# Splitting the outer product of the second convolution step between the GpSimd and Vector engines in the kernel's opening phase

A Trainium2 kernel in raw Bass, reviewed for correctness before it was run.

## The reference

~~~python
import numpy as np
import jax
import jax.numpy as jnp
def _softmax(x, axis=-1):
    return jax.nn.softmax(x, axis=axis)
def _gelu(x):
    return jax.nn.gelu(x, approximate=True)
def _silu(x):
    return jax.nn.silu(x)
def _sigmoid(x):
    return jax.nn.sigmoid(x)
def _layernorm(x, axis=-1, eps=1e-05):
    m = jnp.mean(x, axis=axis, keepdims=True)
    v = jnp.var(x, axis=axis, keepdims=True)
    return (x - m) / jnp.sqrt(v + eps)
def _scatter_add(tgt, idx, src, axis=0):
    return tgt.at[idx].add(src)
def _segment_sum(src, seg, n):
    return jax.ops.segment_sum(src, seg, n)
kernel_name = 'mk_xattn_ffn_d1_seqx_r4_fa3e8d'
def setup_inputs(seed: int=0):
    np.random.seed(seed)
    _w = jnp.asarray
    def _rec_inputs():
        import jax
        import jax.numpy as jnp
        _rk = jax.random.key(seed)
        x = -0.0002928 + 1 * jax.random.normal(jax.random.fold_in(_rk, 1), (8, 256, 512), jnp.float32)
        _lenS = 256 - jax.random.randint(jax.random.fold_in(_rk, 7), (8,), 0, max(1, 256 // 4) + 1, jnp.int32)
        _lenS2 = 256 - jax.random.randint(jax.random.fold_in(_rk, 8), (8,), 0, max(1, 256 // 4) + 1, jnp.int32)
        fside_S2_0 = -0.00337071 + 1.01897 * jax.random.normal(jax.random.fold_in(_rk, 11), (256,), jnp.float32)
        _ctx_2048P = jax.random.normal(jax.random.fold_in(_rk, 12), (8, 16, 512), jnp.float32)
        _ctx_2048c = jax.random.dirichlet(jax.random.fold_in(_rk, 512), 0.3 * jnp.ones((16,), jnp.float32), (8, 256))
        _ctx_2048t = jnp.einsum('bsk,bkd->bsd', _ctx_2048c, _ctx_2048P)
        _ctx_2048t = _ctx_2048t * jax.lax.rsqrt(jnp.mean(jnp.square(_ctx_2048t)) + 1e-12) * 0.953939
        ctx_2048 = 0.000675642 + 1.00031 * (_ctx_2048t + 0.3 * jax.random.normal(jax.random.fold_in(_rk, 612), (8, 256, 512), jnp.float32))
        return (x, fside_S2_0, ctx_2048)
    x, fside_S2_0, ctx_2048 = _rec_inputs()
    def _L0_xattn_setup():
        import jax, jax.numpy as jnp
        import numpy as np
        key = jax.random.key(seed)
        ks = jax.random.split(key, 5)
        B, D, L, NH = (2, 256, 512, 8)
        H = D // NH
        return {'v': jax.random.normal(ks[0], (B, D, L), jnp.float32), 'k': jax.random.normal(ks[1], (H, L), jnp.float32) * 0.1, 'bias': jax.random.normal(ks[2], (D,), jnp.float32), 'x1': jax.random.normal(ks[3], (B, D, L), jnp.float32), 'x2': jax.random.normal(ks[4], (B, D, L), jnp.float32), 'num_heads': NH}
    _L0_xattn_all = _L0_xattn_setup()
    _L0_xattn_in = {k: v for k, v in _L0_xattn_all.items() if k in ('k',)}
    del _L0_xattn_all
    def _L0_ffn_setup():
        import jax, jax.numpy as jnp
        import numpy as np
        HIDDEN = 512
        N_EXPERTS = 8
        N_SHARED = 2
        TOP_K = 2
        MOE_FF = 352
        SHARED_FF = N_SHARED * MOE_FF
        SCALE = 2.5
        BATCH, SEQ = (2, 256)
        key = jax.random.key(seed)
        ks = jax.random.split(key, 8)
        s = 0.02
        return {'hidden_states': jax.random.normal(ks[0], (BATCH, SEQ, HIDDEN), jnp.float32), 'gate_w': jax.random.normal(ks[1], (N_EXPERTS, HIDDEN), jnp.float32) * s, 'shared_wg': jax.random.normal(ks[2], (SHARED_FF, HIDDEN), jnp.float32) * s, 'shared_wu': jax.random.normal(ks[3], (SHARED_FF, HIDDEN), jnp.float32) * s, 'shared_wd': jax.random.normal(ks[4], (HIDDEN, SHARED_FF), jnp.float32) * s, 'exp_wg': jax.random.normal(ks[5], (N_EXPERTS, MOE_FF, HIDDEN), jnp.float32) * s, 'exp_wu': jax.random.normal(ks[6], (N_EXPERTS, MOE_FF, HIDDEN), jnp.float32) * s, 'exp_wd': jax.random.normal(ks[7], (N_EXPERTS, HIDDEN, MOE_FF), jnp.float32) * s}
    _L0_ffn_all = _L0_ffn_setup()
    _L0_ffn_in = {k: v for k, v in _L0_ffn_all.items() if k in ('gate_w', 'shared_wg', 'shared_wu', 'shared_wd', 'exp_wg', 'exp_wu', 'exp_wd')}
    del _L0_ffn_all
    return {'x': x, 'fside_S2_0': fside_S2_0, 'ctx_2048': ctx_2048, 'L0_xattn_k': _L0_xattn_in['k'], 'L0_ffn_gate_w': _L0_ffn_in['gate_w'], 'L0_ffn_shared_wg': _L0_ffn_in['shared_wg'], 'L0_ffn_shared_wu': _L0_ffn_in['shared_wu'], 'L0_ffn_shared_wd': _L0_ffn_in['shared_wd'], 'L0_ffn_exp_wg': _L0_ffn_in['exp_wg'], 'L0_ffn_exp_wu': _L0_ffn_in['exp_wu'], 'L0_ffn_exp_wd': _L0_ffn_in['exp_wd']}
def reference(x, fside_S2_0, ctx_2048, L0_xattn_k, L0_ffn_gate_w, L0_ffn_shared_wg, L0_ffn_shared_wu, L0_ffn_shared_wd, L0_ffn_exp_wg, L0_ffn_exp_wu, L0_ffn_exp_wd):
    import jax
    import jax.numpy as jnp
    def _L0_xattn_ref(v, k, bias, x1, x2, num_heads):
        import jax, jax.numpy as jnp
        import numpy as np
        B, D, L = v.shape
        H = D // num_heads
        fft_size = 2 * L
        vr = v.reshape(B, H, num_heads, L)
        x1r = x1.reshape(B, H, num_heads, L)
        x2r = x2.reshape(B, H, num_heads, L)
        kv = vr[:, :, :, None, :] * x2r[:, :, None, :, :]
        k_f = jnp.fft.rfft(k.astype(jnp.float32), n=fft_size)
        y = jnp.fft.irfft(jnp.fft.rfft(kv, n=fft_size) * k_f[None, :, None, None, :], n=fft_size)[..., :L]
        skip = bias.astype(jnp.float32).reshape(H, num_heads)[None, :, :, None, None]
        y = y + kv * skip
        out = jnp.einsum('bhijl,bhil->bhjl', y, x1r)
        return out.reshape(B, D, L)
    def _L0_ffn_ref(hidden_states, gate_w, shared_wg, shared_wu, shared_wd, exp_wg, exp_wu, exp_wd):
        import jax, jax.numpy as jnp
        import numpy as np
        HIDDEN = 512
        N_EXPERTS = 8
        N_SHARED = 2
        TOP_K = 2
        MOE_FF = 352
        SHARED_FF = N_SHARED * MOE_FF
        SCALE = 2.5
        BATCH, SEQ = (2, 256)
        B, S, D = hidden_states.shape
        T = B * S
        xf = hidden_states.reshape(T, D)
        scores = jax.nn.sigmoid(xf @ gate_w.T)
        topk_w, topk_idx = jax.lax.top_k(scores, TOP_K)
        topk_w = topk_w / (topk_w.sum(axis=-1, keepdims=True) + 1e-20)
        topk_w = topk_w * SCALE
        shared_out = jax.nn.silu(xf @ shared_wg.T) * (xf @ shared_wu.T) @ shared_wd.T
        h = jax.nn.silu(jnp.einsum('td,efd->etf', xf, exp_wg)) * jnp.einsum('td,efd->etf', xf, exp_wu)
        all_out = jnp.einsum('etf,edf->etd', h, exp_wd)
        picked = all_out[topk_idx, jnp.arange(T)[:, None]]
        routed_out = (topk_w[..., None] * picked).sum(axis=1)
        return (shared_out + routed_out).reshape(B, S, D)
    x = x + _L0_xattn_ref(_layernorm(x, axis=-1), L0_xattn_k, fside_S2_0, ctx_2048, ctx_2048, 8)
    x = x + _L0_ffn_ref(_layernorm(x, axis=-1), L0_ffn_gate_w, L0_ffn_shared_wg, L0_ffn_shared_wu, L0_ffn_shared_wd, L0_ffn_exp_wg, L0_ffn_exp_wu, L0_ffn_exp_wd)
    return x
_drawn_inputs = setup_inputs
def setup_inputs(seed=0):
    import zlib
    import numpy as np
    out = dict(_drawn_inputs(seed))
    spreads = {}
    factors = {'L0_ffn_gate_w': 5.244,
     'L0_ffn_shared_wg': 5.792,
     'L0_ffn_shared_wu': 5.672,
     'L0_ffn_shared_wd': 5.672,
     'L0_ffn_exp_wg': 4.618,
     'L0_ffn_exp_wu': 4.499,
     'L0_ffn_exp_wd': 4.514}
    for name, (base, spread) in spreads.items():
        noise = np.random.default_rng([zlib.crc32(name.encode()), seed]).standard_normal(out[name].shape)
        drawn = base * np.exp(spread * noise) if base else spread * noise
        out[name] = jnp.asarray(drawn.astype(out[name].dtype))
    for name, factor in factors.items():
        out[name] = (out[name] * factor).astype(out[name].dtype)
    return out
~~~

## The kernel before

This version passed the check below.

Parts that the change does not touch are left out, as marked.

~~~python
from contextlib import ExitStack
import concourse.bass as bass
from concourse import mybir
ALU = mybir.AluOpType
ACT = mybir.ActivationFunctionType
AX_X = mybir.AxisListType.X
F32 = mybir.dt.float32
F16 = mybir.dt.float16
I32 = mybir.dt.int32
U32 = mybir.dt.uint32
P = 128
B, S, L = 8, 256, 512
NH = 8
H = S // NH
LB = L // P
HG = 8
G = H // HG
RG = HG * NH
TG = B * RG
Q = TG // P
T = B * S
COLS = B * NH * NH
E = 8
FF = 352
FK = -(-FF // P)
SFF = 704
SM = -(-SFF // P)
HALF = SFF % P
SH_GU = LB * 2 * SFF
SH_W = SH_GU + SM * L
SH_PIECE = 1024
SH_PIECES = -(-SH_W // SH_PIECE)
EX_W = 2 * LB * FF + FK * L
EX_PARTS = 4
EX_PIECE = EX_W // EX_PARTS
TILES = 2 * T // P + E - 1
TURNED_LAST = 2
EROWS = T + P
TROWS = E * EROWS + P
ROW_W = 2 * L + 16
SLOT = slice(L, L + 2)
RING = 4
FRONT = 2 * RING
EPS = 1e-5
ROUTE_SCALE = 2.5
WS = 256.0
SLOTS = -(-TILES // RING) * RING
CONST_W = 4 * P + 20 + SLOTS + Q + 1
KREV = L + P
SPLITS = 3
DVE_LOWS = (0, 1, 3, 5, 6, 7, 8, 9, 11) + tuple(range(2 * HG - 2, H, 2))
DOWN_AT = SM
WARM = 20
def xattn_moe(nc, x, ctx, ctx_hidden, skip, krev, gate_w, shared_w, expert_w, consts, table0, zeros, out):
    split_filters = nc.dram_tensor("split_filters", [H, 2 * KREV], F16).ap()
# ... lines 56 to 60 left out
    pair_words = nc.dram_tensor("pair_rows", [TROWS, ROW_W // 2], I32).ap()
    pair_rows = pair_words.bitcast(F16)
    with ExitStack() as stack:
        def sb(name, shape, dt):
            return stack.enter_context(nc.sbuf_tensor(name, shape, dt))
        def sem(name):
            return stack.enter_context(nc.semaphore(name))
        ps = stack.enter_context(nc.psum_tensor("banks", [P, 8, 512], F32))
        arena = sb("arena", [P, E * EX_W], F32)
        place = [0]
        def carve(words):
            place[0] += words
            return arena[:, place[0] - words:place[0]]
        kv = [carve(LB * COLS) for _ in range(2)]
        kvh = [carve(LB * COLS // 2).bitcast(F16) for _ in range(SPLITS)]
        kvl = [carve(LB * COLS // 2).bitcast(F16) for _ in range(SPLITS)]
        prod = carve(LB * COLS)
        vT = [carve(LB * TG) for _ in range(2)]
        cT = [carve(LB * TG) for _ in range(2)]
        filt_raw = carve(L).bitcast(F16)
        filt = [carve(L).bitcast(F16) for _ in range(2)]
# ... lines 82 to 185 left out
        whole = (FK - 1) * P
        hm_tail = slice(FK * P - FF + whole, FK * P)
        warm_ready = sem("warm_ready")
        halves_set = sem("halves_set")
        const_in = sem("const_in")
        small_const_in = sem("small_const_in")
        masks_in = sem("masks_in")
        small_in = sem("small_in")
        x_in = [sem(f"x_in{g}") for g in range(G)]
        ctx_in = [sem(f"ctx_in{g}") for g in range(G)]
        cT_in = [sem(f"cT_in{g}") for g in range(G)]
        first_x_in = [sem(f"first_x_in{i}") for i in range(2)]
        first_filt_in = sem("first_filt_in")
        first_filt_high = sem("first_filt_high")
        first_var = sem("first_var")
        first_rstd = sem("first_rstd")
        first_shift = sem("first_shift")
        first_kv = sem("first_kv")
        filt_all_in = sem("filt_all_in")
        filt_split_l = sem("filt_split_l")
        filt_stored = sem("filt_stored")
        filt_in = sem("filt_in")
        filt_ready = sem("filt_ready")
        filt_split_h = sem("filt_split_h")
        shared_in = [sem(f"shared_in{i}") for i in range(SH_PIECES)]
        stage_in = [sem(f"stage_in{i}") for i in range(RING)]
        early_in = {e: [sem(f"early_in{e}{c}") for c in range(EX_PARTS)] for e in early}
        init_done = sem("init_done")
        base_stored = sem("base_stored")
        rows_sent = sem("rows_sent")
        pads_sent = sem("pads_sent")
        slots_moved = sem("slots_moved")
        ids_in = [sem(f"ids_in{i}") for i in range(RING)]
        rows_in = [sem(f"rows_in{i}") for i in range(RING)]
        hidden_in = [sem(f"hidden_in{i}") for i in range(2)]
        added = [sem(f"added{i}") for i in range(2)]
        last_added = sem("last_added")
        kv_ready = sem("kv_ready")
        kvh_ready = sem("kvh_ready")
        kvl_by_dve = sem("kvl_by_dve")
# ... lines 226 to 231 left out
        tokT_ready = sem("tokT_ready")
        tokT_done = sem("tokT_done")
        skipsum_ready = sem("skipsum_ready")
        skip_done = sem("skip_done")
# ... lines 236 to 278 left out
        GATE, UP = bank[4], bank[5]
        def turns_of(name, g):
            if name == "prep":
                for q in range(Q):
                    yield tokT_done, Q * g + q + 1
            elif name == "skip":
                for q in range(Q):
# ... lines 286 to 305 left out
        def turn_bank(name, g, k):
            n = sum(len(list(turns_of(*w))) for w in turn_order[:turn_order.index((name, g))])
            return bank[6 + (n + k) % 2]
        first_bank = bank[4:4 + Q]
        turned_bank = bank[5]
        def tile_bank(slot, half):
# ... lines 312 to 314 left out
        def first_rows(half, b2):
            q = slice(2 * half, 2 * half + 2)
            return (x_tok[0][b2 * RG:(b2 + 1) * RG, q, :],
                    x_rows[0].rearrange("(q t) r l -> t r q l", t=2)[b2][:, q, :])
# ... lines 319 to 322 left out
        def low_done(s, n=LB - 1):
# ... lines 324 to 326 left out
            return kvl_by_pool, LB * (s - on_dve) + n + 1
        def by_tile(v, q):
            c = COLS // Q
            return v.rearrange("p (a t) -> p a t", t=COLS)[:, :, q * c:(q + 1) * c]
        def heads(v):
            return v.rearrange("p (a r) -> p a r", r=RG)
        def gate_up_part(t, at, m):
# ... lines 334 to 356 left out
        def _(sp):
# ... lines 358 to 367 left out
            def load_hidden(g):
                sp.dma_start(cT[g % 2], ctx_hidden[g]).then_inc(cT_in[g], 16)
            def store(dst, src, done):
                for b2 in range(2):
# ... lines 372 to 408 left out
            sp.dma_start(con[:, 0:P], consts[:, 0:P]).then_inc(const_in, 16)
            sp.dma_start(cT[0], ctx_hidden[0]).then_inc(cT_in[0], 16)
            sp.dma_start(con[:, P:4 * P], consts[:, P:4 * P]).then_inc(masks_in, 16)
            sp.wait_ge(filt_split_l, 1)
# ... lines 413 to 559 left out
        def _(pool):
            def outer(s, tiles=None):
                g, h = divmod(s, HG)
                v = heads(vT[g % 2])[:, :, h * NH:(h + 1) * NH]
                c = heads(cT[g % 2])[:, :, h * NH:(h + 1) * NH]
                shape = [P, B, NH, NH]
                if s >= 2:
                    pool.wait_ge(*low_done(s - 2))
                for lb in range(LB):
                    a = slice(lb * B, (lb + 1) * B)
                    nc.gpsimd.tensor_tensor(
                        kv[s % 2][:, lb * COLS:(lb + 1) * COLS].rearrange("p (b j i) -> p b j i", i=NH, j=NH),
                        v[:, a, None, :].to_broadcast(shape), c[:, a, :, None].to_broadcast(shape),
                        ALU.mult).then_inc(kv_ready, 1)
            def second_outer(q):
                pool.wait_ge(tokT_done, q + 1)
                pairs_of = B // Q
                to = by_tile(kv[1], q).rearrange("p a (b j i) -> p a b j i", i=NH, j=NH)
                shape = [P, LB, NH, NH]
                for b in range(pairs_of):
                    a = slice(pairs_of * q + b, None, B)
                    v, c = (heads(t)[:, a, NH:2 * NH] for t in (vT[0], cT[0]))
                    last = nc.gpsimd.tensor_tensor(to[:, :, b], v[:, :, None, :].to_broadcast(shape),
                                                   c[:, :, :, None].to_broadcast(shape), ALU.mult)
                last.then_inc(kv_ready, 1)
            def first_inverse_root(half):
                q = slice(2 * half, 2 * half + 2)
                pool.wait_ge(first_var, half + 1)
                nc.gpsimd.tensor_tensor(rstd[:, q], var_eps[:, q], minus_half[:, q], ALU.pow).then_inc(first_rstd, 1)
            def low_parts(s):
                if s not in DVE_LOWS:
                    pool.wait_ge(kvh_ready, s + Q)
                    for lb in range(LB):
                        c = slice(lb * COLS, (lb + 1) * COLS)
                        nc.gpsimd.tensor_tensor(kvl[s % SPLITS][:, c], kv[s % 2][:, c], kvh[s % SPLITS][:, c],
                                                ALU.subtract).then_inc(kvl_by_pool, 1)
            def inverse_root(n):
                pool.wait_ge(var_ready, n)
                nc.gpsimd.tensor_tensor(rstd[:], var_eps[:], minus_half[:], ALU.pow).then_inc(rstd_ready, 1)
            def place(q, k):
                return bass.IndirectOffsetOnAxis(ap=row[:, q, k:k + 1], axis=0)
            def send_rows(g):
                pool.wait_ge(pair_ready, g + 1)
                pool.wait_ge(xf_low, Q * (g + 1))
                pool.wait_ge(slots_moved, g + 2)
                for k in range(2):
                    if k == 1:
                        pool.wait_ge(rows_sent, 16 * Q * (2 * g + 1))
                        nc.gpsimd.tensor_copy(first_slot[g].bitcast(I32), second_slot[:].bitcast(I32)
                                              ).then_inc(slots_moved, 1)
                        pool.wait_ge(slots_moved, g + 3)
                    for q in range(Q):
                        nc.gpsimd.indirect_dma_start(out=pair_words, out_offset=place(q, k), in_=kept_words[g][:, q],
                                                     in_offset=None).then_inc(rows_sent, 16)
            def piece(i):
                pool.wait_ge(piece_h, i + 1)
                nc.gpsimd.tensor_tensor(shared_piece(i, d_l, gu_l), as_piece(shared_raw(i), i),
                                        shared_piece(i, d_h, gu_h), ALU.subtract).then_inc(shared_l, 1)
            def expert_low(e, c):
                pool.wait_ge(piece_h, high_done(e, c))
                at, raw = e * (2 * EX_W) + c * EX_PIECE, raw_piece(e, c)
                for i in range(2):
                    w = slice(i * EX_PIECE // 2, (i + 1) * EX_PIECE // 2)
                    last = nc.gpsimd.tensor_tensor(experts[:, at + EX_W:at + EX_W + EX_PIECE][:, w], raw[:, w],
                                                   experts[:, at:at + EX_PIECE][:, w], ALU.subtract)
                last.then_inc(piece_l_pool, 1)
            nc.gpsimd.memset(hTl[:, 0, :], 1.0).then_inc(warm_ready, 1)
            nc.gpsimd.memset(minus_half[:], -0.5).then_inc(halves_set, 1)
            nc.gpsimd.memset(stages[:, SH_PIECE:EX_PIECE], 0.0).then_inc(slots_moved, 1)
            nc.gpsimd.memset(normed_rows[:, Q * L:Q * ROW_W // 2], 0.0).then_inc(slots_moved, 1)
            pool.wait_ge(halves_set, 1)
            first_inverse_root(0)
            first_inverse_root(1)
            pool.wait_ge(cT_in[0], 16)
            for q in range(Q):
                second_outer(q)
            pieces_at = {(0, 3): [0], (0, 4): [1], (0, 5): [2], (0, 6): [3], (0, 7): [4], (1, 0): [5], (1, 2): [6],
                         (1, 3): [7], (1, 5): [8]}
            for g in range(G):
                s0 = g * HG
                for h in range(HG):
                    if g != 1 or h != HG - 1:
                        low_parts(s0 + h)
                    if g == 1 and h == HG - 2:
                        low_parts(s0 + h + 1)
                    if h == HG - 2 and g < G - 1:
                        pool.wait_ge(tokT_done, Q * (g + 2))
                        pool.wait_ge(cT_in[g + 1], 16)
                    if s0 + h + 2 < H:
                        outer(s0 + h + 2)
                    if g == 0 and h == 2:
                        inverse_root(1)
                    elif g > 0 and h == 1:
                        inverse_root(2 * g)
                    elif 0 < g < G - 1 and h == (5 if g == 1 else 4):
# ... lines 655 to 657 left out
                if g == 0:
                    pool.wait_ge(init_done, 48)
                else:
                    send_rows(g - 1)
# ... lines 662 to 665 left out
            def add_tile(t, slot, own, other, done=None):
                if other is not None:
                    pool.wait_ge(added[1 - slot % 2], other)
                pool.sem_inc(pool_passed, 1)
                if own is not None:
                    pool.wait_ge(added[slot % 2], own)
                pool.wait_ge(r_y, t + 1)
                pool.sem_inc(pool_passed, 1)
                pool.wait_ge(base_stored, 32 * G)
                nc.gpsimd.indirect_dma_start(
                    out=out, out_offset=bass.IndirectOffsetOnAxis(ap=ids[slot][:, 0:1], axis=0),
                    in_=yg[slot], in_offset=None, compute_op=ALU.add).then_inc(done or added[slot % 2], 16)
            def before_of(t):
                return pool.value_load(tile_prev[0:1, bass.ds(t, 1)], min_val=16, max_val=16 * TILES)
            add_tile(0, 0, None, None)
            add_tile(1, 1, None, 16)
            add_tile(2, 2, 16, 16)
            pool.wait_ge(tiles_ready, 1)
            for t in range(3, RING + 1):
                add_tile(t, t % RING, 16 * (t // 2), before_of(t))
            with pool.Fori(1, (TILES - 3) // RING) as j:
                for u in range(1, RING + 1):
                    add_tile(RING * j + u, u % RING, 16 * ((RING // 2) * j + u // 2), before_of(RING * j + u))
            add_tile(TILES - 2, (TILES - 2) % RING, 16 * ((TILES - 2) // 2), before_of(TILES - 2))
            own = pool.value_load(last_own[0:1, 0:1], min_val=16, max_val=16 * TILES)
            add_tile(TILES - 1, (TILES - 1) % RING, own, before_of(TILES - 1), last_added)
        @block.tensor
        def _(pe):
# ... lines 694 to 748 left out
            def ranks(g):
# ... lines 750 to 752 left out
                for k in range(Q):
                    last = nc.tensor.matmul(t[:, (k + 1) * E:(Q + 1) * E].rearrange("p (q e) -> p q e", e=E), ones16,
                                            picked[:, k:k + 1, :].to_broadcast([P, Q - k, E]), start=False,
                                            stop=(k == Q - 1))
                last.then_inc(rank_ready, 1)
# ... lines 758 to 772 left out
            def down_products(g, q, first=0, end=SM):
                dst, c = down_bank(g, q), slice(q * P, (q + 1) * P)
                for k in range(first, end):
                    w = slice(k * L, (k + 1) * L)
                    nc.tensor.matmul(dst, hTh[:, k, c], d_h[:, w], start=(k == 0), stop=False)
                    if half_tile(k):
# ... lines 779 to 811 left out
            for q in range(Q):
                pe.wait_ge(v_ready, q + 1)
                transpose_tile(first_bank[q], lambda lb: normed[:, q, lb * P:(lb + 1) * P], tokT_ready)
            first_convolve()
            pe.wait_ge(tokT_done, Q)
            pe.wait_ge(masks_in, 16)
            skip_sum(0, 0)
# ... lines 819 to 951 left out
                    tile_gate_up(t, u % RING, j + u // RING + 1, weights_of(t))
                    tile_down(t - 2, u % 2, RING // 2 * j + u // 2, weights_of(t - 2))
            for t in range(TILES - TURNED_LAST, TILES):
                tile_gate_up(t, t % RING, t // RING + 1, weights_of(t))
                tile_down(t - 2, t % 2, t // 2, weights_of(t - 2))
                tile_hidden(t)
            for t in range(TILES - TURNED_LAST, TILES):
                tile_down(t, t % 2, None, weights_of(t))
        @block.scalar
        def _(act):
            def turn_filter(s):
                act.wait_ge(filt_in, 16 * s)
                if s >= 2:
                    act.wait_ge(conv_ready, LB * (s - 1))
                nc.scalar.activation(filt[s % 2].rearrange("p (t l) -> p t l", t=2), backward(filt_raw, 2), ACT.Copy
                                     ).then_inc(filt_ready, 1)
            def high_parts(s):
                act.wait_ge(kv_ready, LB * s)
                if s >= SPLITS:
                    act.wait_ge(conv_ready, LB * (s - SPLITS + 1))
                nc.scalar.activation(kvh[s % SPLITS], kv[s % 2], ACT.Copy).then_inc(kvh_ready, 1)
            def first_filter_high():
                act.wait_ge(first_filt_in, 16)
                nc.scalar.activation(filt[0][:, 0:L].rearrange("p (t l) -> p t l", t=1),
                                     backward(filt_raw.bitcast(F32), 1), ACT.Copy, scale=WS).then_inc(first_filt_high, 1)
            def first_turned(q):
                act.wait_ge(tokT_ready, q + 1)
                nc.scalar.copy(vT[0].rearrange("p (a t) -> p a t", a=LB)[:, :, q * P:(q + 1) * P],
                               first_bank[q].rearrange("p (a t) -> p a t", a=LB)).then_inc(tokT_done, 1)
            def first_high_parts(q):
                act.wait_ge(first_kv, q + 1)
                nc.scalar.activation(by_tile(kvh[0], q), by_tile(kv[0], q), ACT.Copy).then_inc(kvh_ready, 1)
            def next_parts(s):
                if s < H:
                    turn_filter(s)
                if s + 1 < H:
                    high_parts(s + 1)
# ... lines 989 to 996 left out
            def turned(g, tiles=range(Q)):
                if g >= 2:
                    act.wait_ge(mix_done, HG * (g - 1))
                for q in tiles:
                    act.wait_ge(tokT_ready, Q * g + q + 1)
                    nc.scalar.copy(vT[g % 2].rearrange("p (a t) -> p a t", a=LB)[:, :, q * P:(q + 1) * P],
                                   turn_bank("prep", g, q).rearrange("p (a t) -> p a t", a=LB)
                                   ).then_inc(tokT_done, 1)
            def feed_norm(g):
                act.wait_ge(shift_ready, g + 1)
# ... lines 1007 to 1027 left out
            def gated_silu(g, m, gate=GATE):
                act.wait_ge(gu_ready, SM * g + m + 1)
                p = slice(0, HALF if half_tile(m) else P)
                if g == 0 and m in (1, 2):
                    act.wait_ge(skipsum_ready, Q + 2 * m)
                nc.scalar.activation(silu[p, :], gate[p, :], ACT.Silu, scale=1 / WS).then_inc(silu_ready, 1)
            def gated_high(g, m):
                p = slice(0, HALF if half_tile(m) else P)
                act.wait_ge(hm_done, SM * g + m + 2)
                if g > 0:
# ... lines 1038 to 1066 left out
                nc.scalar.activation(raw, raw, ACT.Copy, scale=WS).then_inc(piece_h, 1)
            for half in range(2):
                act.dma_start(*first_rows(half, 1)).then_inc(first_x_in[half], 16)
            act.dma_start(filt_raw.bitcast(F32), first_filter).then_inc(first_filt_in, 16)
            act.dma_start(con[:, 4 * P:CONST_W], consts[:, 4 * P:CONST_W]).then_inc(small_const_in, 16)
            act.wait_ge(filt_all_in, 16)
            nc.scalar.activation(filt_split[:, 0:KREV], filt_all, ACT.Copy, scale=WS).then_inc(filt_split_h, 1)
            nc.scalar.activation(filt_all, filt_all, ACT.Copy, scale=WS).then_inc(filt_split_h, 1)
            act.wait_ge(first_shift, 1)
            layer_norm(x_tok[0], v_ready, range(0, 2))
            first_filter_high()
            first_high_parts(0)
            act.wait_ge(first_shift, 2)
            layer_norm(x_tok[0], v_ready, range(2, 3))
            first_high_parts(1)
            layer_norm(x_tok[0], v_ready, range(3, Q))
            first_turned(0)
            first_turned(1)
            for q in range(2, Q):
                first_high_parts(q)
                first_turned(q)
            high_parts(1)
            next_parts(1)
            act.wait_ge(small_in, 32)
            nc.scalar.activation(gate_h[:], gate_raw[:], ACT.Copy, scale=WS).then_inc(gate_split_h, 1)
            shared_at = {(0, 3): [0], (0, 4): [1], (0, 5): [2], (0, 6): [3], (0, 7): [4], (0, 8): [5], (1, 1): [6]}
            for g in range(G):
                s0 = g * HG
                for h in range(1, HG + 1):
                    if g == G - 1 and h == HG - 1:
                        break
                    if g == 1 and h == 2:
                        turn_filter(s0 + h + 1)
                        shared(7)
                        high_parts(s0 + h + 2)
                        shared(8)
                        load_sigmoid(0)
                        continue
                    for i in shared_at.get((g, h), ()):
# ... lines 1106 to 1233 left out
        def _(dve):
# ... lines 1235 to 1244 left out
            def first_moments(half):
                tiles, q2 = range(2 * half, 2 * half + 2), slice(2 * half, 2 * half + 2)
                dve.wait_ge(first_x_in[half], 32)
                link(*[nc.vector.bn_stats(stats[:, q, :], x_tok[0][:, q, :]) for q in tiles])
                link(*[nc.vector.bn_aggr(meanvar[:, q, :], stats[:, q, :]) for q in tiles])
                nc.vector.tensor_scalar(var_eps[:, q2], meanvar[:, q2, 1], EPS, None, ALU.add).then_inc(first_var, 1)
            def first_shift_by(half):
                q = slice(2 * half, 2 * half + 2)
                dve.wait_ge(first_rstd, half + 1)
                nc.vector.scalar_tensor_tensor(out=shift[:, q], in0=meanvar[:, q, 0], scalar=-1.0, in1=rstd[:, q],
# ... lines 1255 to 1257 left out
                one = "p (t l) -> p t l"
                nc.vector.scalar_tensor_tensor(out=filt[0][:, L:2 * L].rearrange(one, t=1),
                                               in0=backward(filt_raw.bitcast(F32), 1), scalar=WS,
                                               in1=filt[0][:, 0:L].rearrange(one, t=1), op0=ALU.mult, op1=ALU.subtract
                                               ).then_inc(filt_ready, 1)
            def first_outer(q):
                dve.wait_ge(tokT_ready, q + 1)
                dve.wait_ge(cT_in[0], 16)
                pairs_of = B // Q
                v = first_bank[q].rearrange("p (a b r) -> p a b r", a=LB, b=pairs_of)[:, :, :, 0:NH]
                c = heads(cT[0])[:, :, 0:NH]
                to = by_tile(kv[0], q).rearrange("p a (b j i) -> p a b j i", i=NH, j=NH)
                shape = [P, LB, NH, NH]
                for b in range(pairs_of):
                    a = slice(pairs_of * q + b, None, B)
                    last = nc.vector.tensor_tensor(to[:, :, b], v[:, :, b, None, :].to_broadcast(shape),
                                                   c[:, a, :, None].to_broadcast(shape), ALU.mult)
                last.then_inc(first_kv, 1)
            def first_low(q):
                dve.wait_ge(kvh_ready, q + 1)
                nc.vector.tensor_tensor(by_tile(kvl[0], q), by_tile(kv[0], q), by_tile(kvh[0], q), ALU.subtract
                                        ).then_inc(kvl_by_dve, 1)
            def low_parts(s):
                if s in DVE_LOWS:
                    dve.wait_ge(kvh_ready, s + Q)
                    nc.vector.tensor_tensor(kvl[s % SPLITS], kv[s % 2], kvh[s % SPLITS], ALU.subtract
                                            ).then_inc(kvl_by_dve, 1)
            def finish(s, h, g):
                products(s, h, g)
                total(s, h)
            def products(s, h, g, blocks=range(LB)):
                if s > 0:
                    dve.wait_ge(mix_done, s)
                for n in blocks:
                    dve.wait_ge(conv_ready, LB * s + n + 1)
                    c = heads(cT[g % 2])[:, n * B:(n + 1) * B, h * NH:(h + 1) * NH]
                    nc.vector.tensor_tensor(
                        prod[:, n * COLS:(n + 1) * COLS].rearrange("p (b j i) -> p b j i", i=NH, j=NH),
                        bank[n].rearrange("p (b j i) -> p b j i", i=NH, j=NH),
                        c[:, :, None, :].to_broadcast([P, B, NH, NH]), ALU.mult).then_inc(prod_done, 1)
            def total(s, h):
                dve.wait_ge(prod_done, LB * s + LB)
                nc.vector.tensor_reduce(heads(mixT)[:, :, h * NH:(h + 1) * NH],
                                        prod.rearrange("p (a j i) -> p a j i", i=NH, j=NH), AX_X, ALU.add
                                        ).then_inc(mix_done, 1)
            def tile_moments(src, tiles):
# ... lines 1304 to 1337 left out
            def pick(g):
# ... lines 1339 to 1341 left out
                link(nc.vector.tensor_copy(topf[:], topi[:, :, 0:2]))
                shape = [P, Q, 2, E]
                for k in range(2):
                    shape = [P, Q, E]
                    i = nc.vector.tensor_tensor(onehot[:, :, k, :], iota8[:, None, :].to_broadcast(shape),
                                                topf[:, :, k:k + 1].to_broadcast(shape), ALU.is_equal)
                    link(i)
                nc.vector.tensor_tensor(picked[:, 0:Q, :], onehot[:, :, 0, :], onehot[:, :, 1, :], ALU.add
# ... lines 1350 to 1353 left out
            def pair_places(g):
# ... lines 1355 to 1358 left out
                link(nc.vector.tensor_tensor(rank[:], t[:, 0:Q * E].rearrange("p (q e) -> p q e", e=E),
                                             next_row[:, None, :].to_broadcast([P, Q, E]), ALU.add))
                nc.vector.tensor_tensor(next_row[:], next_row[:], t[:, Q * E:(Q + 1) * E], ALU.add
                                        ).then_inc(rank_used, 1)
# ... lines 1363 to 1370 left out
            def pair_weights(g):
                link(nc.vector.tensor_scalar(wsum[:], wsum[:], 1e-20, None, ALU.add))
                link(nc.vector.reciprocal(winv[:], wsum[:]))
                link(nc.vector.tensor_tensor(wtop[:], top[:, :, 0:2], winv[:, :, None].to_broadcast([P, Q, 2]), ALU.mult))
                slots = (first_slot[g], second_slot[:])
                link(*[nc.vector.tensor_scalar(slots[k][:, :, 1], wtop[:, :, k], ROUTE_SCALE / WS, None, ALU.mult)
                       for k in range(2)], nc.vector.tensor_copy(slots[0][:, :, 0].bitcast(I32), tok_ids[:]))
                nc.vector.tensor_copy(slots[1][:, :, 0].bitcast(I32), tok_ids[:]).then_inc(pair_ready, 1)
            def tile_counts():
# ... lines 1380 to 1385 left out
                link(nc.vector.scalar_tensor_tensor(out=t_no[:], in0=tile_no, scalar=float(-TILES),
                                                    in1=n_end[:, E - 1:E].to_broadcast([1, SLOTS]), op0=ALU.add, op1=ALU.add))
                shape = [1, SLOTS, E]
                link(nc.vector.tensor_tensor(past[:], t_no[:, :, None].to_broadcast(shape),
                                             n_end[:, None, :].to_broadcast(shape), ALU.is_ge),
                     nc.vector.tensor_scalar(t_empty[:], t_no[:], 0.0, float(E * EROWS), ALU.is_lt, ALU.mult),
                     nc.vector.tensor_scalar(tile_prev[:], tile_no, 1.0, None, ALU.add))
            def tile_rows():
                shape = [1, SLOTS, E]
                link(nc.vector.tensor_tensor(past_n[:], past[:], n_f[:, None, :].to_broadcast(shape), ALU.mult),
                     nc.vector.tensor_reduce(t_exp[:], past[:], AX_X, ALU.add),
                     nc.vector.tensor_tensor(t_no[:], t_no[:], t_empty[:], ALU.add),
# ... lines 1398 to 1402 left out
                link(nc.vector.tensor_tensor(t_row[:], t_row[:], t_start, ALU.subtract),
                     nc.vector.tensor_scalar(tile_w[:], t_exp[:], float(E - 1), float(2 * EX_W), ALU.min, ALU.mult),
                     nc.vector.tensor_scalar(tile_need[:], t_exp[:], 2.0, float(E - 1), ALU.max, ALU.min))
                follows = slice(1, SLOTS)
                link(nc.vector.tensor_scalar(tile_need[:], tile_need[:], float(EX_PARTS),
                                             float(low_count(pool_expert) - pool_expert * EX_PARTS), ALU.mult, ALU.add),
# ... lines 1409 to 1422 left out
            def gated_product(g, m, up=UP):
                dve.wait_ge(silu_ready, SM * g + m + 1)
                if not isinstance(m, int) or SM * g + m > 0:
                    dve.wait_ge(hl_ready, SM * g + m)
                p = slice(0, HALF if half_tile(m) else P)
                if half_tile(m):
                    up = GATE[HALF:2 * HALF, :]
                nc.vector.scalar_tensor_tensor(out=hm[p, :], in0=up, scalar=1 / WS, in1=silu[p, :], op0=ALU.mult,
                                               op1=ALU.mult).then_inc(hm_done, 1)
            def gated_low(g, m):
                dve.wait_ge(hh_ready, SM * g + m + 1)
                p = slice(0, HALF if half_tile(m) else P)
                one = "p o t -> p (o t)"
                low = hTh[HALF:2 * HALF, 0:1, :] if half_tile(m) else hTl[p, bass.ds(m, 1), :]
# ... lines 1437 to 1468 left out
                    out=experts[:, bass.ds(at + EX_W, EX_PIECE)], in0=raw_piece(e, c), scalar=WS,
                    in1=experts[:, bass.ds(at, EX_PIECE)], op0=ALU.mult, op1=ALU.subtract).then_inc(piece_l, 1)
            def expert(e, *parts):
                for c in parts or range(EX_PARTS):
                    expert_piece(e, c)
            first_moments(0)
            filter_low()
            first_shift_by(0)
            first_moments(1)
            first_outer(0)
            first_shift_by(1)
            first_outer(1)
            first_filter_low()
            first_low(0)
            first_low(1)
            first_outer(2)
            first_outer(3)
            first_low(2)
            first_low(3)
            dve.wait_ge(small_const_in, 16)
            dve.wait_ge(masks_in, 16)
            nc.vector.tensor_copy(next_row[:], first_row).then_inc(hm_done, 1)
            nc.vector.tensor_copy(masks16[:], con[:, 2 * P:4 * P])
            nc.vector.tensor_scalar(picked[:, Q, :], iota8, 0.0, None, ALU.mult)
            skip_product(0, 0)
            skip_product(0, 1)
            products(0, 0, 0, range(0, LB - 1))
            low_parts(1)
            products(0, 0, 0, range(LB - 1, LB))
            total(0, 0)
            skip_term(0, 0)
            skip_product(0, 2)
            skip_term(0, 1)
            skip_product(0, 3)
            for h in range(1, HG):
                low_parts(h + 1)
                finish(h, h, 0)
                if h == 1:
                    value_moments(1)
                elif h == 2:
                    values(1)
                    skip_term(0, 2)
                    skip_term(0, 3)
                elif h == 3:
                    dve.wait_ge(gate_split_h, 1)
                    nc.vector.scalar_tensor_tensor(out=gate_l[:], in0=gate_raw[:], scalar=WS, in1=gate_h[:],
                                                   op0=ALU.mult, op1=ALU.subtract).then_inc(gate_split_l, 1)
            for g in range(1, G):
                s0 = g * HG
                if g == 1:
                    products(s0, 0, g, range(0, LB - 1))
                    low_parts(s0 + 1)
                    products(s0, 0, g, range(LB - 1, LB))
                    mixed_tile(0, 0)
                    mixed_tile(0, 1)
# ... lines 1524 to 1528 left out
                    mixed_moments(0, True)
                    products(s0 + 1, 1, g, range(0, 1))
                elif g == 2:
                    low_parts(s0 + 1)
                    products(s0, 0, g)
                    mixed(g - 1)
                    add_shared(g - 2, 0)
                    total(s0, 0)
                    add_shared(g - 2, 1)
                else:
                    low_parts(s0 + 1)
                    products(s0, 0, g)
                    mixed_tile(g - 1, 0)
                    mixed_tile(g - 1, 1)
# ... lines 1543 to 1556 left out
                if g == 1:
                    products(s0 + 1, 1, g, range(1, LB))
                    feed_low(0, range(0, 1))
                    total(s0 + 1, 1)
                    feed_low(0, range(1, 3))
                    products(s0 + 2, 2, g, range(0, 1))
                    low_parts(s0 + 3)
                    feed_low(0, range(3, Q))
                    products(s0 + 2, 2, g, range(1, LB))
                    total(s0 + 2, 2)
                else:
# ... lines 1568 to 1571 left out
                if g == 1:
                    products(s0 + 3, 3, g, range(0, LB - 1))
                gated(g - 1, 0)
                if g == 1:
                    products(s0 + 3, 3, g, range(LB - 1, LB))
                    total(s0 + 3, 3)
                    skip_product(1, 0)
# ... lines 1579 to 1715 left out
def kernel(x, fside_S2_0, ctx_2048, L0_xattn_k, L0_ffn_gate_w, L0_ffn_shared_wg, L0_ffn_shared_wu, L0_ffn_shared_wd,
# ... lines 1717 to 1738 left out
    arrays = {
        "x": a["x"], "ctx": a["ctx"],
        "ctx_hidden": a["ctx"].reshape(B, G, RG, LB, P).transpose(1, 4, 3, 0, 2).reshape(G, P, LB * TG),
        "skip": np.tile(a["skip"].reshape(G, RG).T, (2, 1)),
# ... lines 1743 to 1750 left out
    args = [nc.dram_tensor(k, v.shape, mybir.dt.from_np(v.dtype), kind="ExternalInput").ap() for k, v in arrays.items()]
    out = nc.dram_tensor("out", (T + P, L), F32, kind="ExternalOutput").ap()
# ... lines 1753 to 1756 left out
~~~

## The change

The opening phase is limited by GpSimd, which built all four tiles of `kv[1]` after the Scalar engine had copied each transposed tile out of PSUM. The change leaves tiles 0 and 1 on GpSimd and builds tiles 2 and 3 on the Vector engine, reading the transposed values directly from `first_bank[q]` as `first_outer` already does. A new semaphore `second_kv` holds back the Scalar engine's copies of those two banks and its high-part conversion of step 1. GpSimd's two remaining tiles raise `kv_ready` by two each so later thresholds stay the same, and the Vector engine runs `low_parts(1)` before the first products.

~~~diff
--- before.py
+++ after.py
@@ -200,8 +200,9 @@
         first_var = sem("first_var")
         first_rstd = sem("first_rstd")
         first_shift = sem("first_shift")
         first_kv = sem("first_kv")
+        second_kv = sem("second_kv")
         filt_all_in = sem("filt_all_in")
         filt_split_l = sem("filt_split_l")
         filt_stored = sem("filt_stored")
         filt_in = sem("filt_in")
@@ -580,9 +581,9 @@
                     a = slice(pairs_of * q + b, None, B)
                     v, c = (heads(t)[:, a, NH:2 * NH] for t in (vT[0], cT[0]))
                     last = nc.gpsimd.tensor_tensor(to[:, :, b], v[:, :, None, :].to_broadcast(shape),
                                                    c[:, :, :, None].to_broadcast(shape), ALU.mult)
-                last.then_inc(kv_ready, 1)
+                last.then_inc(kv_ready, Q // 2)
             def first_inverse_root(half):
                 q = slice(2 * half, 2 * half + 2)
                 pool.wait_ge(first_var, half + 1)
                 nc.gpsimd.tensor_tensor(rstd[:, q], var_eps[:, q], minus_half[:, q], ALU.pow).then_inc(first_rstd, 1)
@@ -630,10 +631,11 @@
             pool.wait_ge(halves_set, 1)
             first_inverse_root(0)
             first_inverse_root(1)
             pool.wait_ge(cT_in[0], 16)
-            for q in range(Q):
+            for q in range(2):
                 second_outer(q)
+            pool.wait_ge(tokT_done, Q)
             pieces_at = {(0, 3): [0], (0, 4): [1], (0, 5): [2], (0, 6): [3], (0, 7): [4], (1, 0): [5], (1, 2): [6],
                          (1, 3): [7], (1, 5): [8]}
             for g in range(G):
                 s0 = g * HG
@@ -966,8 +968,10 @@
                 nc.scalar.activation(filt[s % 2].rearrange("p (t l) -> p t l", t=2), backward(filt_raw, 2), ACT.Copy
                                      ).then_inc(filt_ready, 1)
             def high_parts(s):
                 act.wait_ge(kv_ready, LB * s)
+                if s == 1:
+                    act.wait_ge(second_kv, 2)
                 if s >= SPLITS:
                     act.wait_ge(conv_ready, LB * (s - SPLITS + 1))
                 nc.scalar.activation(kvh[s % SPLITS], kv[s % 2], ACT.Copy).then_inc(kvh_ready, 1)
             def first_filter_high():
@@ -1081,11 +1085,14 @@
             first_high_parts(1)
             layer_norm(x_tok[0], v_ready, range(3, Q))
             first_turned(0)
             first_turned(1)
-            for q in range(2, Q):
-                first_high_parts(q)
-                first_turned(q)
+            first_high_parts(2)
+            first_high_parts(3)
+            act.wait_ge(second_kv, 1)
+            first_turned(2)
+            act.wait_ge(second_kv, 2)
+            first_turned(3)
             high_parts(1)
             next_parts(1)
             act.wait_ge(small_in, 32)
             nc.scalar.activation(gate_h[:], gate_raw[:], ACT.Copy, scale=WS).then_inc(gate_split_h, 1)
@@ -1272,8 +1279,19 @@
                     a = slice(pairs_of * q + b, None, B)
                     last = nc.vector.tensor_tensor(to[:, :, b], v[:, :, b, None, :].to_broadcast(shape),
                                                    c[:, a, :, None].to_broadcast(shape), ALU.mult)
                 last.then_inc(first_kv, 1)
+            def second_outer(q):
+                pairs_of = B // Q
+                v = first_bank[q].rearrange("p (a b r) -> p a b r", a=LB, b=pairs_of)[:, :, :, NH:2 * NH]
+                c = heads(cT[0])[:, :, NH:2 * NH]
+                to = by_tile(kv[1], q).rearrange("p a (b j i) -> p a b j i", i=NH, j=NH)
+                shape = [P, LB, NH, NH]
+                for b in range(pairs_of):
+                    a = slice(pairs_of * q + b, None, B)
+                    last = nc.vector.tensor_tensor(to[:, :, b], v[:, :, b, None, :].to_broadcast(shape),
+                                                   c[:, a, :, None].to_broadcast(shape), ALU.mult)
+                last.then_inc(second_kv, 1)
             def first_low(q):
                 dve.wait_ge(kvh_ready, q + 1)
                 nc.vector.tensor_tensor(by_tile(kvl[0], q), by_tile(kv[0], q), by_tile(kvh[0], q), ALU.subtract
                                         ).then_inc(kvl_by_dve, 1)
@@ -1483,19 +1501,20 @@
             first_low(1)
             first_outer(2)
             first_outer(3)
             first_low(2)
+            second_outer(2)
             first_low(3)
+            second_outer(3)
             dve.wait_ge(small_const_in, 16)
             dve.wait_ge(masks_in, 16)
             nc.vector.tensor_copy(next_row[:], first_row).then_inc(hm_done, 1)
             nc.vector.tensor_copy(masks16[:], con[:, 2 * P:4 * P])
             nc.vector.tensor_scalar(picked[:, Q, :], iota8, 0.0, None, ALU.mult)
             skip_product(0, 0)
             skip_product(0, 1)
-            products(0, 0, 0, range(0, LB - 1))
             low_parts(1)
-            products(0, 0, 0, range(LB - 1, LB))
+            products(0, 0, 0)
             total(0, 0)
             skip_term(0, 0)
             skip_product(0, 2)
             skip_term(0, 1)
~~~

## The check

The check is the build for the chip, then a run in the instruction-level simulator with its race detector on. The run must end, and the outputs must be finite and agree with the reference within bounds. The ways it can end:

A. it passes
B. a data race: two accesses to the same memory (SBUF, PSUM or DRAM) that nothing orders, a PSUM bank conflict among them
C. a semaphore race: a wait that different increments can meet, or an increment or clear that is not ordered with a wait and can change what the wait sees
D. deadlock or hang: instructions wait on each other for ever, whether the build finds the cycle, the simulator stops, or the run times out
E. NaN or inf turns up in an output or on the way
F. wrong values: finite, but they differ from the reference by more than the check allows
G. a read of memory that was never written or still holds another tile's data, or an access out of bounds
H. the build refuses the kernel: no space, an operand or instruction that the hardware rules do not allow, or a check of the builder such as low-precision accumulation
I. the chip stops the program with an error

## The review, before the run

**PSUM banks 6 and 7 (`first_bank[2]`, `first_bank[3]`).** This is the riskiest area. The Trainium skill's "PSUM — Partial Sum Buffer" says two engines on one bank and quadrant collide even when both only read.
- PE writes the banks. DVE now reads each twice, in `first_outer(q)` and `second_outer(q)`, and ACT reads it once in `first_turned(q)`.
- `second_outer` has no `tokT_ready` wait, but `first_outer(2)` and `first_outer(3)` took those waits earlier on the same engine. The same holds for `cT_in[0]`.
- ACT runs `act.wait_ge(second_kv, 1)` before `first_turned(2)` and `act.wait_ge(second_kv, 2)` before `first_turned(3)`. DVE emits tile 2 before tile 3, so each value names one bank.
- Banks 4 and 5 are unchanged: `first_high_parts(0)` and `(1)` still precede their copies.
- PE's reuse after `pe.wait_ge(tokT_done, Q)` follows `first_turned(3)`, and therefore both new DVE reads.

**`kv[1]`.**
- GpSimd writes tiles 0 and 1, DVE tiles 2 and 3. `by_tile` gives each q its own 128 columns in every 512-column block, so the writes are disjoint.
- ACT `high_parts(1)` waits for `kv_ready` 4 and `second_kv` 2, which covers both writers.
- DVE `low_parts(1)` waits for `kvh_ready` 5. That increment comes from ACT after the `second_kv` wait, so even the same-engine read after write goes through a semaphore.
- GpSimd `outer(3)` rewrites `kv[1]` behind `low_done(1)`, which lies after all of this.

**Counts.**
- `kv_ready`: two calls times `Q // 2` = 2 gives 4 = LB. `outer(2)` brings it to 8, which is what `high_parts(2)` expects.
- `kvh_ready`: four from `first_high_parts`, a fifth from `high_parts(1)`. `s + Q` still fits.
- `tokT_done`: still four, in tile order, from ACT only.
- `kvl_by_dve`: still four `first_low` increments, then `low_parts(1)`.
- `second_kv`: two increments, from DVE only.

**`vT[0]`, `cT[0]`.** `outer(2)` reads from all four tiles of `vT[0]`. The removed `second_outer(3)` used to supply that wait; the new `pool.wait_ge(tokT_done, Q)` replaces it. The extra DVE reads of `cT[0]` finish before any `mix_done`, through `low_parts(1)`.

**Deadlock.**
- DVE `first_low(2)` needs `first_high_parts(2)`, which needs `first_outer(2)`.
- DVE `first_low(3)` needs `first_high_parts(3)`, which ACT issues before its first `second_kv` wait. With that wait between the two high parts, `second_outer(2)` would still release it.
- `second_outer(3)` then releases `first_turned(3)`, which releases PE and GpSimd.
- Moving `low_parts(1)` ahead of all `products(0, 0, 0)` makes it depend on GpSimd's first two tiles and ACT only. Neither waits for products or convolution, so no cycle forms. The four product blocks still wait on `conv_ready` 1 to 4.

**Shapes and values.**
- `first_bank[q]` as `p a b r` with `NH:2 * NH` selects the rows of head step 1. `a = slice(pairs_of * q + b, None, B)` picks the same batch in each of the four blocks.
- Each operand is [128, 4, 8, 8], with i from v innermost and j from c, as in the GpSimd version.
- Only one input is in PSUM. `vT` is an fp32 copy of the same bank, so the products agree.

**Least trusted place.** `last.then_inc(kv_ready, Q // 2)` is the only visible compute increment above 1. The Trainium skill's "Trainium Kernel Development and Optimization" says compute semaphores increment by 1. That could be a builder rule, but it reads as the usual convention beside the DMA's 16, and a step of 2 meets every visible threshold. A hidden waiter on an odd `kv_ready` value is also conceivable, though visible uses are multiples of LB. One more semaphore should fit.

Chances: A 87%, B 4%, C 1%, D 2%, E 0.5%, F 1%, G 0.5%, H 3.5%, I 0.5%.

Forecast: A

## The result

The version passed the check. It also gave the right result on a Trainium2 chip.

## An earlier try

An earlier version of this change read memory that it had not written, or went out of bounds:

~~~text
RuntimeError: Attempt to read data for sbuf tensor arena (id: 6) accessed memory that's partially uninitialized
~~~

From that version to this one:

~~~diff
--- before.py
+++ after.py
@@ -628,18 +628,19 @@
             nc.gpsimd.memset(minus_half[:], -0.5).then_inc(halves_set, 1)
             nc.gpsimd.memset(stages[:, SH_PIECE:EX_PIECE], 0.0).then_inc(slots_moved, 1)
             nc.gpsimd.memset(normed_rows[:, Q * L:Q * ROW_W // 2], 0.0).then_inc(slots_moved, 1)
             pool.wait_ge(halves_set, 1)
             first_inverse_root(0)
             first_inverse_root(1)
             pool.wait_ge(cT_in[0], 16)
             for q in range(2):
                 second_outer(q)
+            pool.wait_ge(tokT_done, Q)
             pieces_at = {(0, 3): [0], (0, 4): [1], (0, 5): [2], (0, 6): [3], (0, 7): [4], (1, 0): [5], (1, 2): [6],
                          (1, 3): [7], (1, 5): [8]}
             for g in range(G):
                 s0 = g * HG
                 for h in range(HG):
                     if g != 1 or h != HG - 1:
                         low_parts(s0 + h)
                     if g == 1 and h == HG - 2:
                         low_parts(s0 + h + 1)
~~~

## Which parts matter

Each of these was run through the same check:

- the change without its part at lines 584 to 584 (from `last.then_inc(kv_ready, 1)`) of the kernel before: deadlocked ("DeadlockException: Deadlock detected! / simulate(): machine quiescent with 6 timeline(s) still parked — deadlock: /   core 0 I-102: parked on SemWait { wait: SyncWait { sync_type: semaphore, id: 131, ant_name: Some("filt_ready"), wait_mode: sem_ge_imm, wait_value: Some(8), wait_reg: None }, receive_overhead_ns: 0 }")
- the change without its part at lines 634 to 970 (from `for q in range(Q):`) of the kernel before: failed with a data race ("RaceCondition: Single-core race (core 0) / READ(arena) without proper synchronization with prior op WRITE(arena) which is Pool instruction #16, but this READ is only synchronized with Pool instructions through #15. / Prior Instruction I-1142 :  PL TensorTensor wait:S[tokT_done]>=3 out=[dt.float32@arena_set+2304:[[34816, 128], [512, 4], [1, 64]]] in=[dt.float32@arena_set+12552:[[34816, 128], [512, 4], [0, 8], [1, 8]], dt.float32@arena_set+16648:[[34816, 128], [512, 4], [1, 8], [0, 8]]] op=AluOpType.mult ")
- the change without its part at lines 1085 to 1087 (from `for q in range(2, Q):`) of the kernel before: failed with a data race ("PsumBankConflict: PSUM bank conflict (core 0): DVE READ(banks) and the earlier Activation READ(banks) both use PSUM bank 6, partitions 0-31, and nothing orders them: the earlier instruction is Activation instruction #17 and engine DVE is only synchronized with Activation instructions through #16. Two engines may not access one 2048-byte PSUM bank within the same 32-partition quadrant at the same time, reads included and whether or not their bytes overlap (here partitions 0-127 on Activation and 0-127 on DVE): the bank is one single-ported RAM per partiti")

## Why

The version passed the check. Three runs with a part left out and one earlier try fix most of the explanation.

**Banks 6 and 7.** `first_bank[2]` and `first_bank[3]` are `bank[6]` and `bank[7]`. The Vector engine now reads each a second time, in `second_outer`, while the Scalar engine copies the same bank in `first_turned`.
- What orders them is `act.wait_ge(second_kv, 1)` before `first_turned(2)` and `act.wait_ge(second_kv, 2)` before `first_turned(3)`. The Vector engine emits tile 2 before tile 3, so each value stands for one bank.
- With the old loop over `first_high_parts(q)` and `first_turned(q)` put back, the check reported a `PsumBankConflict` on bank 6, a DVE read against an Activation read. The tool found DVE ordered only behind Activation instruction #16, while the clash was with #17.
- This fits the code. `first_low(2)` waits for `first_high_parts(2)`, and in that variant the next Scalar instruction is `first_turned(2)`.

**`vT[0]` in `outer(2)`.** `outer(2)` reads head rows of all eight batches, so it needs all four transposed tiles.
- Before the change, `second_outer(3)` waited for `tokT_done` 4. With `range(2)` the highest such wait is 2.
- `low_done(0)` does not stand in for it. From the Scalar engine, `first_low(3)` waits for nothing later than `first_high_parts(3)`, which that engine issues before `first_turned(2)`.
- The earlier try lacked `pool.wait_ge(tokT_done, Q)` and stopped on a partially uninitialised read of `arena`. Adding that line is the whole difference, so it decides the matter.

**The count on `kv_ready`.** Two GpSimd tiles at `Q // 2` = 2 give 4, which is LB. `outer(2)` brings the count to 8, as `high_parts(2)` expects.
- With increments of 1, every total is two short. After `outer(7)` it is 2 + 6·4 = 26, and `high_parts(7)` waits for 28.
- That variant deadlocked, and the printed waiter wants `filt_ready` 8. Counting one for the first filter and one per `turn_filter`, 8 comes from `turn_filter(7)`. In `next_parts` order that follows `high_parts(7)` of `next_parts(6)`.
- The missing two could come only from `outer(8)`. In GpSimd order it stands behind `pool.wait_ge(tokT_done, Q * (g + 2))`, which is 8 and is raised by the Scalar engine's `turned(1)`. The place of `turned(1)` is in lines left out, so closing the cycle there is inference.

**`kv[1]`.** GpSimd writes tiles 0 and 1, and the Vector engine writes tiles 2 and 3, in disjoint columns.
- With the part at lines 634 to 970 undone (the cut to `range(2)`, the GpSimd wait, and the gate in `high_parts`), the check reported a data race against a GpSimd write.
- The write's offset, 2304 = 2048 + 256, is tile 2 of `kv[1]`. GpSimd then also built tiles 2 and 3, but `kv_ready` reached 4 after tile 1. The reader is not named; `high_parts(1)`, which waits for exactly 4, fits.

**What is not settled.**
- The gate `if s == 1: act.wait_ge(second_kv, 2)` was undone only together with the loop cut. The Scalar engine already waits for `second_kv` 2 before `first_turned(3)`, which directly precedes `high_parts(1)`, so the gate looks redundant; leaving out it alone was not run.
- The old order of `low_parts(1)` among the products was not run in the new version.
- Whether the change saves time is not shown.

## On a chip

A simulator pass alone leaves open how the engines interleave on silicon around banks 6 and 7, where the skill page on PSUM says even two reads collide on one bank and quadrant. Here the result states that the version was also right on a Trainium2 chip; no chip timing is shown.

## The review in hindsight

The review forecast A and was right. Two steps decided it, and each is confirmed by a version that failed without it. One was pairing each `second_kv` value with one bank ahead of `first_turned`, where the old loop gave a bank conflict. The other was "The removed `second_outer(3)` used to supply that wait; the new `pool.wait_ge(tokT_done, Q)` replaces it", and without that line the earlier try read unwritten memory. The count "two calls times `Q // 2` = 2 gives 4 = LB" also held, since increments of 1 deadlocked.

The review is right that the `second_kv` wait in `high_parts(1)` covers the Vector engine's tiles. It leaves unsaid that `act.wait_ge(second_kv, 2)` before `first_turned(3)`, earlier on the same engine, already does so. The doubt about an increment of 2 was fair to raise and came to nothing.

## What to carry to other kernels

When work moves from one engine to another, list the waits the removed instructions carried, because later instructions on the old engine may have relied on them. Recount every semaphore the moved work used to raise, since a total that stays short can deadlock many steps later. When an engine gains a read of a PSUM bank, order it against every other engine's access to that bank within the same 32-partition quadrant, reads included.
